# A change to a kernel

A Trainium2 kernel in Tile for eight cores. Each change is traced through the code before it is run; then its result is given, and at the end why.

## The inputs

From the reference program:

~~~python
kernel_name = 'mk_adj_seq_d2_adj_r2_edc3fb'
~~~

The reference program's inputs, by name, type and shape, before any split over the cores:

~~~text
x: bfloat16 [64, 128, 256]
adj: bfloat16 [64, 128, 128]
L0_gnn_Wq: bfloat16 [256, 256]
L0_gnn_bq: bfloat16 [256]
L0_gnn_Wk: bfloat16 [256, 256]
L0_gnn_bk: bfloat16 [256]
L0_gnn_Wv: bfloat16 [256, 256]
L0_gnn_bv: bfloat16 [256]
L0_gnn_Wo: bfloat16 [256, 256]
L0_gnn_bo: bfloat16 [256]
L0_gnn_g1: bfloat16 [256]
L0_gnn_b1: bfloat16 [256]
L0_gnn_g2: bfloat16 [256]
L0_gnn_b2: bfloat16 [256]
L0_gnn_Wf1: bfloat16 [256, 1024]
L0_gnn_bf1: bfloat16 [1024]
L0_gnn_Wf2: bfloat16 [1024, 256]
L0_gnn_bf2: bfloat16 [256]
L1_gnn_W1: bfloat16 [256, 256]
L1_gnn_a_src1: bfloat16 [8, 32]
L1_gnn_a_dst1: bfloat16 [8, 32]
L1_gnn_g1: bfloat16 [256]
L1_gnn_b1: bfloat16 [256]
L1_gnn_W2: bfloat16 [256, 256]
L1_gnn_a_src2: bfloat16 [1, 256]
L1_gnn_a_dst2: bfloat16 [1, 256]
L1_gnn_g2: bfloat16 [256]
L1_gnn_b2: bfloat16 [256]
~~~

## The kernel

This version passes the check below. Parts that the changes do not touch are left out, as marked.

~~~python
import math
import concourse.bass as bass
import concourse.tile as tile
from concourse import mybir
from concourse.libnrt import PhysicalAddress
from concourse.masks import make_identity
from concourse.replica_groups import get_dma_mask_from_physical, logical_to_physical_core_id
from concourse.kernels.custom_comms.operand import get_peer_info
BF = mybir.dt.bfloat16
F32 = mybir.dt.float32
AF = mybir.ActivationFunctionType
OP = mybir.AluOpType
# ... lines 13 to 15 left out
G = 8
NP = 4
D = 256
H = 8
# ... lines 20 to 25 left out
def kernel(tc, ins, outs):
# ... lines 27 to 29 left out
    with ExitStack() as ctx:
        ctx.enter_context(nc.allow_low_precision(reason="bf16 activations"))
        ctx.enter_context(nc.allow_non_contiguous_dma(reason="small"))
        cst = ctx.enter_context(tc.tile_pool(name="cst", bufs=1))
        wk = ctx.enter_context(tc.tile_pool(name="wk", bufs=2))
        w4 = ctx.enter_context(tc.tile_pool(name="w4", bufs=4))
        sm = ctx.enter_context(tc.tile_pool(name="sm", bufs=8))
        ps = ctx.enter_context(tc.tile_pool(name="ps", bufs=8, space=bass.MemoryType.PSUM))
        dr = ctx.enter_context(tc.tile_pool(name="dr", bufs=4, space=bass.MemoryType.DRAM))
        def mm():
            return ps.tile([128, 512], F32, name="mm")
        def mmb():
            return ps.tile([128, 1024], BF, name="mm")
        cur = {"load": None, "insts": []}
        NS = mybir.DependencyInfo(mybir.DependencyClass.NoSync, mybir.DependencyReason.DATA)
        def phase(table, after=()):
            ld = nc.scalar.preload_act_table_set(table)
            for i in cur["insts"] + list(after):
                tc.add_manual_dep(ld.ins, i.ins.name, NS, reason="table phase")
            cur["load"], cur["insts"] = ld, []
        def act(**kw):
            i = nc.scalar.activation(**kw)
            if kw["func"] in (AF.Exp, AF.Ln, AF.Gelu):
                tc.add_manual_dep(i.ins, cur["load"].ins.name, NS, reason="table phase")
                cur["insts"].append(i)
            return i
        EXPS, GELU = "natural_log_exp_and_others", "gelu_and_others"
        phase(EXPS)
        res = cst.tile([128, 2, NP * 512], BF, name="res")
        xs = cst.tile([128, G, D], BF, name="xs")
# ... lines 60 to 87 left out
        wk_ = wload("L0_gnn_Wk", D)
        nc.sync.dma_start(out=xs[:, 4:8], in_=xr[:, 4:8])
        wv = wload("L0_gnn_Wv", D)
        nc.sync.dma_start(out=adjs[:], in_=adj.rearrange("g p m -> p g m"))
        wo = wload("L0_gnn_Wo", D)
        rows = cst.tile([1, 6, 256], BF, name="rows")
        nc.sync.dma_start(out=rows[:, 0, :], in_=ins["L0_gnn_bo"][:].unsqueeze(0))
        nc.sync.dma_start(out=rows[:, 1, :], in_=ins["L0_gnn_bf2"][:].unsqueeze(0))
        vload(vecs[1])
        wf1 = wload("L0_gnn_Wf1", 1024)
        wf2 = wload("L0_gnn_Wf2", D, kt=8)
        w1x = cst.tile([128, 2, 264], BF, name="w1x")
        nc.sync.dma_start(out=w1x[:, :, 0:256], in_=ins["L1_gnn_W1"].rearrange("(k p) n -> p k n", p=128))
        w2x = cst.tile([128, 2, 257], BF, name="w2x")
        nc.sync.dma_start(out=w2x[:, :, 0:256], in_=ins["L1_gnn_W2"].rearrange("(k p) n -> p k n", p=128))
        nc.sync.dma_start(out=rows[:, 2, :], in_=ins["L1_gnn_a_src1"].rearrange("h k -> (h k)").unsqueeze(0))
        nc.sync.dma_start(out=rows[:, 3, :], in_=ins["L1_gnn_a_dst1"].rearrange("h k -> (h k)").unsqueeze(0))
        nc.sync.dma_start(out=rows[:, 4, :], in_=ins["L1_gnn_a_src2"][:])
        nc.sync.dma_start(out=rows[:, 5, :], in_=ins["L1_gnn_a_dst2"][:])
        ident = cst.tile([128, 128], BF, name="ident")
        make_identity(nc, ident[:])
        ones = cst.tile([128, 128], BF, name="ones")
        nc.gpsimd.memset(ones[:], 1.0)
# ... lines 111 to 116 left out
        cm1 = cst.tile([128, 1], F32, name="cm1")
        nc.gpsimd.memset(cm1[:], C1)
        pc = cst.tile([128, 64], F32, name="pc")
        def col(n, c):
            return pc[:, row[n] + c:row[n] + c + 1]
        def ln_stats(src, n, eps, act=act):
            st = sm.tile([128, n, 6], F32, name="lnst")
            mv = sm.tile([128, n, 2], F32, name="lnmv")
            for i, a in enumerate(src):
                nc.vector.bn_stats(out=st[:, i, :], in_=a)
            for i in range(n):
                nc.vector.bn_aggr(out=mv[:, i, :], in_=st[:, i, :])
            rs = sm.tile([128, n], F32, name="lnrs")
            act(out=rs[:], in_=mv[:, :, 1], func=AF.Ln, bias=eps[:], scale=1.0)
            act(out=rs[:], in_=rs[:], func=AF.Exp, scale=-0.5)
            nm = sm.tile([128, n], F32, name="lnnm")
            nc.vector.scalar_tensor_tensor(out=nm[:], in0=mv[:, :, 0], scalar=-1.0, in1=rs[:], op0=OP.mult, op1=OP.mult)
            return rs, nm
# ... lines 135 to 152 stand in the diff
            pt = mmb()
            v = pt[:].rearrange("p (c t) -> p c t", c=2)
            for c in range(2):
                for i in range(n):
                    nc.tensor.transpose(v[:, c, i * 128:(i + 1) * 128], xn[:, i, c * 128:(c + 1) * 128], ident[:])
            for c in range(2):
                affine(engs[c], dst[:, c, :], v[:, c, 0:n * 128], col(gname, c), col(bname, c))
        def affine(e, dst, src, sc, bi):
            if e == "a":
                act(out=dst, in_=src, func=AF.Identity, bias=bi, scale=sc if sc is not None else 1.0)
            elif sc is None:
                nc.vector.tensor_scalar(out=dst, in0=src, scalar1=bi, scalar2=None, op0=OP.add)
            else:
                nc.vector.tensor_scalar(out=dst, in0=src, scalar1=sc, scalar2=bi, op0=OP.mult, op1=OP.add)
        def pcols(i):
            ptp = mmb()
            nc.tensor.transpose(ptp[:, 0:32], prms[i][:], ident[0:32, 0:32])
            nc.vector.tensor_copy(out=pc[:, 32 * i:32 * i + 32], in_=ptp[:, 0:32])
        pcols(0)
        qT = cst.tile([128, 2, 1024], BF, name="qT")
        kT = cst.tile([128, 2, 1024], BF, name="kT")
        V = cst.tile([128, G, H, 33], BF, name="V")
        nc.gpsimd.memset(V[:, :, :, 32:33], 1.0)
        m0 = cst.tile([128, G, 128], BF, name="m0")
        m1 = cst.tile([128, G, 128], BF, name="m1")
        bor = cst.tile([128, 256], BF, name="bor")
        bfr = cst.tile([128, 256], BF, name="bfr")
        def l0_proj(q):
# ... lines 181 to 234 stand in the diff
        hb = hid
        attn = cst.tile([128, G, D], BF, name="attn")
        attT = cst.tile([128, 2, 1024], BF, name="attT")
        Es = {}
        def l0_sc(p):
# ... lines 240 to 245 stand in the diff
                        for r_ in range(2):
                            rg = 2 * half + r_
                            rp = slice(32 * rg, 32 * rg + 32)
                            t = slice((g0 + j) * 128, (g0 + j + 1) * 128)
# ... lines 250 to 317 stand in the diff
        blk = cst.tile([48, 8, 128], BF, name="blk")
        sel = cst.tile([48, 8, 128], BF, name="sel")
        for o in (0, 32):
            nc.gpsimd.tensor_copy(out=blk[o:o + 16], in_=ident[o:o + 16, o:o + 8].unsqueeze(2).to_broadcast([16, 8, 128]))
            nc.gpsimd.tensor_copy(out=sel[o:o + 16], in_=ident[o:o + 16, o + 8:o + 16].unsqueeze(2).to_broadcast([16, 8, 128]))
# ... lines 323 to 351 stand in the diff
        snd = [cst.tile([128, 512], BF, name=f"snd{p}") for p in range(NP)]
        rts = {}
        def l1_a1(p):
# ... lines 355 to 388 stand in the diff
                for h in range(4):
# ... lines 390 to 466 stand in the diff
            nc.gpsimd.tensor_copy(out=wc[:, :, 17:18], in_=ws2[:, :, 0:1])
            sq = cst.tile([128, 2, 2, 18], BF, name="gsq")
            for k in range(2):
                for (lo, hi, gn, bn) in ((0, 16, "L1_gnn_g1", "L1_gnn_b1"), (16, 18, "L1_gnn_g2", "L1_gnn_b2")):
# ... lines 471 to 483 stand in the diff
            for (lo, hi, lim) in ((0, 8, 24.0), (8, 16, 70.0), (16, 17, 24.0), (17, 18, 70.0)):
# ... lines 485 to 510 stand in the diff
                    with tc.For_i(0, G, 1) as g:
                        slow(sl, g)
        joined = cst.tile([128, 1], BF, name="joined")
        nc.gpsimd.memset(res[:, 1, 0:1], 0.0)
        def slow(sl, g):
            A = nc.scalar.activation
            t = bass.ds(g * 128, 128)
            def norm(src, eps, gn, bn):
                rs, nm = ln_stats([src], 1, eps, A)
                xn = sl.tile([128, 1, D], BF, name="s_xn")
                normalize(nc.vector, xn[:, 0, :], src, rs, nm, 0)
                nT = sl.tile([128, 2, 128], BF, name="s_nT")
                transpose_affine(nT, xn, 1, gn, bn, "vv")
                return nT
            def soft(l, a, wgt, out, rhs):
                mx = sm.tile([128, 1], F32, name="s_mx")
                nc.vector.tensor_reduce(out=mx[:], in_=l[:], axis=AX.X, op=OP.max)
                nc.vector.tensor_scalar(out=mx[:], in0=mx[:], scalar1=-1.0, scalar2=None, op0=OP.mult)
                e = sl.tile([128, 128], F32, name="s_e")
                A(out=e[:], in_=l[:], func=AF.Exp, bias=mx[:], scale=1.0)
                z = sm.tile([128, 2], F32, name="s_z")
                nc.vector.tensor_reduce(out=z[:, 0:1], in_=e[:], axis=AX.X, op=OP.add)
                if wgt is not None:
                    nc.vector.tensor_tensor(out=e[:], in0=e[:], in1=wgt, op=OP.mult)
                    nc.vector.tensor_reduce(out=z[:, 1:2], in_=e[:], axis=AX.X, op=OP.add)
                    nc.vector.tensor_scalar(out=z[:, 0:1], in0=z[:, 0:1], scalar1=1e-6, scalar2=None, op0=OP.mult)
# ... lines 537 to 539 left out
                nc.vector.tensor_scalar(out=w[:], in0=e[:], scalar1=z[:, 0:1], scalar2=None, op0=OP.mult)
                pt = mmb()
                nc.tensor.transpose(pt[:, 0:128], w[:], ident[:])
                wT = sl.tile([128, 128], BF, name="s_wT")
                nc.vector.tensor_copy(out=wT[:], in_=pt[:, 0:128])
                n = rhs.shape[-1]
                o = mm()
# ... lines 547 to 549 left out
            a2 = sl.tile([128, 128], F32, name="s_a2")
            aw = sl.tile([128, 128], F32, name="s_aw")
            ag_ = sl.tile([128, 128], BF, name="s_ag")
            nc.vector.tensor_copy(out=ag_[:].unsqueeze(1), in_=adjs[:, bass.ds(g, 1), :])
            ag = ag_[:]
            Vg = sl.tile([128, H, 33], BF, name="s_V")
            nc.vector.tensor_copy(out=Vg[:].unsqueeze(1), in_=V[:, bass.ds(g, 1), :, :])
            xg = sl.tile([128, D], BF, name="s_xg")
# ... lines 558 to 570 left out
            pt = mmb()
            for c in range(2):
                nc.tensor.transpose(pt[:, c * 128:(c + 1) * 128], at[:, c * 128:(c + 1) * 128], ident[:])
            aT = sl.tile([128, 2, 128], BF, name="s_aT")
            nc.vector.tensor_copy(out=aT[:].rearrange("p c n -> p (c n)"), in_=pt[:, 0:256])
            o = mm()
            for k in range(2):
                nc.tensor.matmul(o[:, 0:256], lhsT=aT[:, k, :], rhs=wo[:, k, :], start=k == 0, stop=k == 1)
            hs = sl.tile([128, D], BF, name="s_h")
            nc.vector.tensor_tensor(out=hs[:], in0=o[:, 0:256], in1=xg[:], op=OP.add)
            nT = norm(hs[:], eps0, "L0_gnn_g2", "L0_gnn_b2")
            nc.vector.tensor_tensor(out=hs[:], in0=hs[:], in1=bfr[:], op=OP.add)
            gs = sl.tile([128, 8, 128], BF, name="s_g")
            for c in range(8):
                u = mm()
                for k in range(2):
                    nc.tensor.matmul(u[:, 0:128], lhsT=wf1[:, k, c * 128:(c + 1) * 128], rhs=nT[:, k, :], start=k == 0, stop=k == 1)
                A(out=gs[:, c, :], in_=u[:, 0:128], func=AF.Gelu, bias=pc[:, row["bf1"] + c:row["bf1"] + c + 1])
            o = mm()
            for c in range(8):
                nc.tensor.matmul(o[:, 0:256], lhsT=gs[:, c, :], rhs=wf2[:, c, :], start=c == 0, stop=c == 7)
            nc.vector.tensor_tensor(out=hs[:], in0=o[:, 0:256], in1=hs[:], op=OP.add)
            idf = sl.tile([128, 128], F32, name="s_id")
            nc.vector.tensor_copy(out=idf[:], in_=ident[:])
            def gat(w, src, gn, bn, nh, asrc, adst, dst):
                nT = norm(src, eps1, gn, bn)
                o = mm()
                for k in range(2):
                    nc.tensor.matmul(o[:, 0:256], lhsT=nT[:, k, :], rhs=w[:, k, 0:256], start=k == 0, stop=k == 1)
                hh = sl.tile([128, D], BF, name="s_hh")
                nc.vector.tensor_copy(out=hh[:], in_=o[:, 0:256])
                st = sl.tile([128, 2, nh], F32, name=f"s_st{nh}")
                tb = sl.tile([128, D], F32, name="s_tb")
                for i, av in enumerate((asrc, adst)):
                    nc.vector.tensor_tensor(out=tb[:], in0=o[:, 0:256], in1=av, op=OP.mult)
                    nc.vector.tensor_reduce(out=st[:, i, :], in_=tb[:].rearrange("p (h d) -> p h d", h=nh), axis=AX.X, op=OP.add)
                dd = D // nh
                for h in range(nh):
                    nc.vector.tensor_copy(out=l[:], in_=st[:, 1, h:h + 1].to_broadcast([128, 128]))
                    p = mm()
                    nc.tensor.matmul(p[:, 0:128], lhsT=l[:], rhs=idf[:], start=True, stop=True)
                    u = sl.tile([128, 128], F32, name="s_u")
                    nc.vector.tensor_scalar(out=u[:], in0=p[:, 0:128], scalar1=st[:, 0, h:h + 1], scalar2=None, op0=OP.add)
                    nc.vector.scalar_tensor_tensor(out=u[:], in0=u[:], scalar=0.2, in1=u[:], op0=OP.mult, op1=OP.max)
                    nc.vector.tensor_tensor(out=u[:], in0=u[:], in1=ag, op=OP.add)
                    soft(u, None, None, at[:, h * dd:(h + 1) * dd], hh[:, h * dd:(h + 1) * dd])
                nc.vector.tensor_tensor(out=dst, in0=at[:], in1=src, op=OP.add)
            x4s = sl.tile([128, D], BF, name="s_x4")
            gat(w1x, hs[:], "L1_gnn_g1", "L1_gnn_b1", H, abs_[:, 0, :], abs_[:, 1, :], x4s[:])
# ... lines 620 to 686 stand in the diff
        outv = out.rearrange("(r c g) p d -> c p r g d", r=8, c=NP)
        with tc.collective(replica_groups=[list(range(8))], shared_outs=[recv[:]], sems=NP) as cc:
            for k in range(NP):
                for arm in tc.SwitchCoreId([ET.Pool, ET.SP], n=128):
                    r = arm.logical % 8
                    dst = logical_to_physical_core_id(arm.logical - r)
                    if r == 0:
                        if k == 0:
                            cc.wait_entry_barrier(synchronizes=[recv[:]])
                        cnt = sum(bin(get_dma_mask_from_physical(logical_to_physical_core_id(arm.logical + q), dst)).count("1") for q in range(1, 8))
                        nc.sync.dma_start(out=outv[k, :, 0], in_=snd[k][:].rearrange("p (g d) -> p g d", g=2))
                        cc.wait_inc(cc.sems[k], cnt, acquire=[recv[:, k]])
                        for q in range(1, 8):
                            nc.sync.dma_start(out=outv[k, :, q], in_=recv[:, k, q, :].rearrange("p (g d) -> p g d", g=2))
                    else:
                        info = get_peer_info(arm.pa, PhysicalAddress.from_phys(dst, node_id=arm.pa.node_id))
                        cc.remote_dma(recv[:, k, r, :], snd[k][:], remote_sem=cc.sems[k], pid=info.peer_pid, routing_id=info.peer_routing_id, dma_engine_mask=info.peer_dma_mask)
~~~

## The check

Each version is built for the chip and then run in the instruction-level simulator with its race detector on. The run must end, and the outputs must be finite and agree with the reference within bounds. A version can fail by a data race, a semaphore race, a deadlock, NaN or inf, wrong values, a read of memory that it has not written, or a refusal by the build. The simulator fills memory that was never written with NaN and refuses most reads of bytes that still belong to an earlier tile. Tile gives a tile its slot at its first write; tiles of one tag take their slots in the order in which the code first writes them, while other ready work may be reordered; a deadlock over slots is found when the kernel is built.

## Change 1, to the kernel above

~~~diff
--- before.py
+++ after.py
@@ -135,18 +135,40 @@
         def ln_steps(src, n, eps):
             st = sm.tile([128, n, 6], F32, name="lnst")
             mv = sm.tile([128, n, 2], F32, name="lnmv")
+            yield "V", 0.41 * n
             for i, a in enumerate(src):
                 nc.vector.bn_stats(out=st[:, i, :], in_=a)
             for i in range(n):
                 nc.vector.bn_aggr(out=mv[:, i, :], in_=st[:, i, :])
-            yield 0.42 * n + 0.15
+            yield "A", 0.45
             rs = sm.tile([128, n], F32, name="lnrs")
             act(out=rs[:], in_=mv[:, :, 1], func=AF.Ln, bias=eps[:], scale=1.0)
             act(out=rs[:], in_=rs[:], func=AF.Exp, scale=-0.5)
+            yield "V", 0.08
             nm = sm.tile([128, n], F32, name="lnnm")
             nc.vector.scalar_tensor_tensor(out=nm[:], in0=mv[:, :, 0], scalar=-1.0, in1=rs[:], op0=OP.mult, op1=OP.mult)
-            yield 0.9
             return rs, nm
+        def norm_steps(dst, src, rs, nm, n, e):
+            for i in range(n):
+                yield e, 0.26 if e == "V" else 0.53
+                normalize(nc.vector if e == "V" else nc.gpsimd, dst[:, i, :], src(i), rs, nm, i)
+        def tr_steps(dst, xn, n, gname, bname, engs):
+            pt = []
+            last = []
+            for c in range(2):
+                p_ = yield ("P", 0.11 * n) + (((last[0],),) if last else ())
+                if not pt:
+                    pt.append(mmb())
+                v = pt[0][:].rearrange("p (c t) -> p c t", c=2)
+                for i in range(n):
+                    nc.tensor.transpose(v[:, c, i * 128:(i + 1) * 128], xn[:, i, c * 128:(c + 1) * 128], ident[:])
+                last.append(p_)
+            out = []
+            for c in range(2):
+                o_ = yield ("A" if engs[c] == "a" else "V", (0.32 if engs[c] == "v" else 0.45) if n == 2 else (0.45 if engs[c] == "v" else 0.6), (last[c],))
+                affine(engs[c], dst[:, c, :], v[:, c, 0:n * 128], col(gname, c), col(bname, c))
+                out.append(o_)
+            return out
         def normalize(eng, dst, src, rs, nm, i):
             eng.tensor_scalar(out=dst, in0=src, scalar1=rs[:, i:i + 1], scalar2=nm[:, i:i + 1], op0=OP.mult, op1=OP.add)
         def transpose_affine(dst, xn, n, gname, bname, engs):
@@ -181,54 +203,61 @@
             gs = range(4 * q, 4 * q + 4)
             rs, nm = yield from ln_steps([xs[:, g, :] for g in gs], 4, eps0)
             xn = wk.tile([128, 4, D], BF, name="xn")
-            for i, g in enumerate(gs):
-                normalize(nc.vector, xn[:, i, :], xs[:, g, :], rs, nm, i)
-            yield 1.1
+            yield from norm_steps(xn, lambda i: xs[:, gs[i], :], rs, nm, 4, "V")
             nT = wk.tile([128, 2, 512], BF, name="nT")
-            transpose_affine(nT, xn, 4, "L0_gnn_g1", "L0_gnn_b1", "vv")
-            yield 1.6
+            n_ = yield from tr_steps(nT, xn, 4, "L0_gnn_g1", "L0_gnn_b1", "vv")
             sl = slice(512 * q, 512 * q + 512)
             for w, dst, b, es in ((wq, qT, "L0_gnn_bq", "aa"), (wk_, kT, "L0_gnn_bk", "vv")):
                 for c in range(2):
+                    p_ = yield "P", 0.85, n_
                     p = mm()
                     for k in range(2):
                         nc.tensor.matmul(p[:], lhsT=w[:, k, c * 128:(c + 1) * 128], rhs=nT[:, k, :], start=k == 0, stop=k == 1)
+                    yield ("A" if es[c] == "a" else "V"), 0.6, (p_,)
                     affine(es[c], dst[:, c, sl], p[:], None, col(b, c))
-                    yield 0.5
             for i in range(0, 4, 2):
+                p_ = yield "P", 0.85, n_
                 p = mm()
                 for j in range(2):
                     for k in range(2):
                         nc.tensor.matmul(p[:, j * 256:(j + 1) * 256], lhsT=nT[:, k, (i + j) * 128:(i + j + 1) * 128], rhs=wv[:, k, :], start=k == 0, stop=k == 1)
                 g = 4 * q + i
+                yield "A", 0.48, (p_,)
                 act(out=V[:, g:g + 2, :, 0:32], in_=p[:].rearrange("p (g h d) -> p g h d", g=2, h=H), func=AF.Copy)
-                yield 0.5
         def masks():
+            yield "P", 0.9
             pt = mmb()
             for g in range(G):
                 nc.tensor.transpose(pt[:, g * 128:(g + 1) * 128], adjs[:, g, :], ident[:])
             aT = pt[:].rearrange("p (g n) -> p g n", g=G)
             ew = w4.tile([128, 2, G, 128], BF, name="R")
             e0, w0 = ew[:, 0], ew[:, 1]
+            yield "A", 1.0
             act(out=e0, in_=aT, func=AF.Exp, bias=cm0[:], scale=2.0)
+            yield "V", 0.6
             nc.vector.tensor_scalar(out=w0, in0=aT, scalar1=0.75, scalar2=0.25, op0=OP.mult, op1=OP.add)
+            yield "A", 1.0
+            act(out=m1[:], in_=aT, func=AF.Exp, bias=cm1[:], scale=1.0)
+            yield "V", 0.6
             nc.vector.tensor_tensor(out=m0[:], in0=e0, in1=w0, op=OP.mult)
-            act(out=m1[:], in_=aT, func=AF.Exp, bias=cm1[:], scale=1.0)
         def rowbias():
             bvB = cst.tile([128, 2, 128], BF, name="bvB")
+            yield "V", 0.28
             for c in range(2):
                 nc.vector.tensor_copy(out=bvB[:, c, :], in_=col("L0_gnn_bv", c).to_broadcast([128, 128]))
+            yield "P", 0.8
             p = mm()
             nc.tensor.matmul(p[:, 0:256], lhsT=ones[0:1, :], rhs=rows[:, 0, :], start=True, stop=False)
             for k in range(2):
                 nc.tensor.matmul(p[:, 0:256], lhsT=bvB[:, k, :], rhs=wo[:, k, :], start=False, stop=k == 1)
+            nc.tensor.matmul(p[:, 256:512], lhsT=ones[0:1, :], rhs=rows[:, 1, :], start=True, stop=True)
+            yield "A", 0.27
             act(out=bor[:], in_=p[:, 0:256], func=AF.Copy)
-            p2 = mm()
-            nc.tensor.matmul(p2[:, 0:256], lhsT=ones[0:1, :], rhs=rows[:, 1, :], start=True, stop=True)
-            act(out=bfr[:], in_=p2[:, 0:256], func=AF.Copy)
-        def resid(q):
-            for p in (2 * q, 2 * q + 1):
-                nc.gpsimd.tensor_tensor(out=xb[:, 2 * p:2 * p + 2], in0=xs[:, 2 * p:2 * p + 2], in1=bor[:].unsqueeze(1).to_broadcast([128, 2, D]), op=OP.add)
+            yield "A", 0.27
+            act(out=bfr[:], in_=p[:, 256:512], func=AF.Copy)
+        def resid(p):
+            yield "G", 1.1
+            nc.gpsimd.tensor_tensor(out=xb[:, 2 * p:2 * p + 2], in0=xs[:, 2 * p:2 * p + 2], in1=bor[:].unsqueeze(1).to_broadcast([128, 2, D]), op=OP.add)
         rD = cst.tile([128, G, H], F32, name="rD")
         xb = xs
         hid = cst.tile([128, G, D], BF, name="hid")
@@ -240,6 +269,7 @@
             g0 = 2 * p
             E = w4.tile([128, 2, 2, 2, 2, 128], BF, name="R")
             for half in range(2):
+                p_ = yield "P", 0.5, ()
                 sc = [mm(), mm()]
                 for c in range(2):
                     for j in range(2):
@@ -250,68 +280,80 @@
                             o = (c * 2 + j) * 128
                             nc.tensor.matmul(sc[r_][:, o:o + 128], lhsT=kT[rp, c, t], rhs=qT[rp, c, t], start=True, stop=True)
                 for r_ in range(2):
+                    yield "A", 0.48, (p_,)
                     act(out=E[:, half, r_].rearrange("p c g n -> p (c g n)"), in_=sc[r_][:], func=AF.Exp, scale=INV)
-                yield 1.2
             Es[p] = E
         def l0_attn(p):
             g0 = 2 * p
             E = Es.pop(p)
             for half in range(2):
+                e_ = yield "V", 0.6, ()
                 Ev = E[:, half].rearrange("p r c g n -> p (r c) (g n)")
                 nc.vector.tensor_tensor(out=Ev, in0=Ev, in1=m0[:, g0:g0 + 2, :].rearrange("p g n -> p (g n)").unsqueeze(1).to_broadcast([128, 4, 256]), op=OP.mult)
-            yield 1.4
+            d_ = []
             for j in range(2):
                 g = g0 + j
+                p_ = yield "P", 0.25, (e_,)
                 o = mm()
                 ov = o[:, 0:264].rearrange("p (h d) -> p h d", h=H)
                 for h in range(H):
                     nc.tensor.matmul(ov[:, h, :], lhsT=E[:, (h % 4) // 2, h % 2, h // 4, j, :], rhs=V[:, g, h, :], start=True, stop=True)
+                r_ = yield "V", 0.12, (p_,)
                 rd = rD[:, g, :]
                 nc.vector.reciprocal(out=rd, in_=ov[:, :, 32])
+                d_.append((yield "V", 0.34, (r_,)))
                 nc.vector.tensor_tensor(out=attn[:, g, :].rearrange("p (h d) -> p h d", h=H), in0=ov[:, :, 0:32], in1=rd.unsqueeze(2).to_broadcast([128, H, HD]), op=OP.mult)
-            yield 1.3
+            yield "P", 0.43, d_
             pt = mmb()
             v = pt[:].rearrange("p (c t) -> p c t", c=2)
             for c in range(2):
                 for j in range(2):
                     nc.tensor.transpose(v[:, c, j * 128:(j + 1) * 128], attn[:, g0 + j, c * 128:(c + 1) * 128], ident[:])
-            act(out=attT[:, :, g0 * 128:(g0 + 2) * 128], in_=v[:, :, 0:256], func=AF.Copy)
-            yield 0.8
+            yield ATTT, 0.33 if ATTT == "V" else 0.48
+            if ATTT == "V":
+                nc.vector.tensor_copy(out=attT[:, :, g0 * 128:(g0 + 2) * 128], in_=v[:, :, 0:256])
+            else:
+                act(out=attT[:, :, g0 * 128:(g0 + 2) * 128], in_=v[:, :, 0:256], func=AF.Copy)
+            yield "P", 0.85
             o = mm()
             for j in range(2):
                 for k in range(2):
                     nc.tensor.matmul(o[:, j * 256:(j + 1) * 256], lhsT=attT[:, k, (g0 + j) * 128:(g0 + j + 1) * 128], rhs=wo[:, k, :], start=k == 0, stop=k == 1)
+            yield "V", 0.6
             nc.vector.tensor_tensor(out=hid[:, g0:g0 + 2, :], in0=o[:].rearrange("p (g d) -> p g d", g=2), in1=xb[:, g0:g0 + 2, :], op=OP.add)
-            yield 1.6
         h2T = cst.tile([128, 2, 1024], BF, name="h2T")
         def ffn_ln(p):
             g0 = 2 * p
             rs, nm = yield from ln_steps([hid[:, g0 + j, :] for j in range(2)], 2, eps0)
             xn = w4.tile([128, 2, D], BF, name="xn2")
-            for j in range(2):
-                normalize(nc.vector if p >= 2 else nc.gpsimd, xn[:, j, :], hid[:, g0 + j, :], rs, nm, j)
-            yield 1.2
-            transpose_affine(h2T[:, :, g0 * 128:(g0 + 2) * 128], xn, 2, "L0_gnn_g2", "L0_gnn_b2", "va")
+            yield from norm_steps(xn, lambda j: hid[:, g0 + j, :], rs, nm, 2, NORM2[p])
+            yield from tr_steps(h2T[:, :, g0 * 128:(g0 + 2) * 128], xn, 2, "L0_gnn_g2", "L0_gnn_b2", "va")
+        def ffn_bias(p):
+            g0 = 2 * p
+            yield "G", 1.1
             nc.gpsimd.tensor_tensor(out=hb[:, g0:g0 + 2, :], in0=hid[:, g0:g0 + 2, :], in1=bfr[:].unsqueeze(1).to_broadcast([128, 2, D]), op=OP.add)
-            yield 1.3
         gT = cst.tile([128, 8, 1024], BF, name="gT")
         def ffn_up(q):
             sl = slice(512 * q, 512 * q + 512)
             for c in range(8):
+                p_ = yield "P", 0.75, ()
                 u = mm()
                 for k in range(2):
                     nc.tensor.matmul(u[:], lhsT=wf1[:, k, c * 128:(c + 1) * 128], rhs=h2T[:, k, sl], start=k == 0, stop=k == 1)
+                yield "A", 0.58, (p_,)
                 act(out=gT[:, c, sl], in_=u[:], func=AF.Gelu, bias=pc[:, row["bf1"] + c:row["bf1"] + c + 1])
-                yield 0.57
         x3 = hid
         def ffn_down(p):
             g0 = 2 * p
-            o = mm()
             for j in range(2):
-                for c in range(8):
-                    nc.tensor.matmul(o[:, j * 256:(j + 1) * 256], lhsT=gT[:, c, (g0 + j) * 128:(g0 + j + 1) * 128], rhs=wf2[:, c, :], start=c == 0, stop=c == 7)
+                for cc_ in range(0, 8, 4):
+                    p_ = yield "P", 0.65, ()
+                    if j == 0 and cc_ == 0:
+                        o = mm()
+                    for c in range(cc_, cc_ + 4):
+                        nc.tensor.matmul(o[:, j * 256:(j + 1) * 256], lhsT=gT[:, c, (g0 + j) * 128:(g0 + j + 1) * 128], rhs=wf2[:, c, :], start=c == 0, stop=c == 7)
+            yield "V", 0.6, (p_,)
             nc.vector.tensor_tensor(out=x3[:, g0:g0 + 2, :], in0=o[:].rearrange("p (g d) -> p g d", g=2), in1=hb[:, g0:g0 + 2, :], op=OP.add)
-            yield 2.6
         ws2 = cst.tile([128, 2, 128], BF, name="ws2")
         wst = cst.tile([128, 2, 48], BF, name="wst")
         nc.gpsimd.memset(wst[:], 0.0)
@@ -323,29 +365,33 @@
         abs_ = cst.tile([128, 4, 256], BF, name="abs")
         def l1_weights():
             for i in range(2):
+                p_ = yield "P", 0.45, ()
                 ab = mm()
                 nc.tensor.matmul(ab[:], lhsT=ones[0:1, :], rhs=rows[:, 2 + 2 * i:4 + 2 * i, :].rearrange("p a f -> p (a f)"), start=True, stop=True)
+                a_ = yield "A", 0.48, (p_,)
                 act(out=abs_[:, 2 * i:2 * i + 2].rearrange("p a f -> p (a f)"), in_=ab[:], func=AF.Copy)
-            yield 1.5
             tmp = w4.tile([128, 4, 2, 256], BF, name="R")
             red = cst.tile([128, 2, 2, 8], F32, name="wred")
             red2 = cst.tile([128, 2, 2], F32, name="wred2")
+            g_ = []
             for i in range(4):
                 w = w1x if i < 2 else w2x
+                g_.append((yield "G", 1.1))
                 nc.gpsimd.tensor_tensor(out=tmp[:, i], in0=w[:, :, 0:256], in1=abs_[:, i, :].unsqueeze(1).to_broadcast([128, 2, 256]), op=OP.mult)
-            yield 5.0
             for i in range(2):
+                yield "V", 0.6, (g_[i],)
                 nc.vector.tensor_reduce(out=red[:, i], in_=tmp[:, i].rearrange("p k (h d) -> p k h d", h=H), axis=AX.X, op=OP.add)
+                yield "V", 0.6, (g_[2 + i],)
                 nc.vector.tensor_reduce(out=red2[:, i], in_=tmp[:, 2 + i], axis=AX.X, op=OP.add)
-            yield 2.8
-            nc.vector.tensor_copy(out=w1x[:, :, 256:264], in_=red[:, 1])
+            yield "G", 0.5
+            nc.gpsimd.tensor_copy(out=w1x[:, :, 256:264], in_=red[:, 1])
             for o in (0, 32):
-                nc.vector.tensor_copy(out=wst[:, :, o:o + 8], in_=red[:, 1])
-                nc.vector.tensor_copy(out=wst[:, :, o + 8:o + 16], in_=red[:, 0])
-            nc.vector.tensor_copy(out=w2x[:, :, 256:257], in_=red2[:, 1].unsqueeze(2))
+                nc.gpsimd.tensor_copy(out=wst[:, :, o:o + 8], in_=red[:, 1])
+                nc.gpsimd.tensor_copy(out=wst[:, :, o + 8:o + 16], in_=red[:, 0])
+            yield "G", 0.5
+            nc.gpsimd.tensor_copy(out=w2x[:, :, 256:257], in_=red2[:, 1].unsqueeze(2))
             for k in range(2):
-                nc.vector.tensor_copy(out=ws2[:, k, :], in_=red2[:, 0, k:k + 1].to_broadcast([128, 128]))
-            yield 1.0
+                nc.gpsimd.tensor_copy(out=ws2[:, k, :], in_=red2[:, 0, k:k + 1].to_broadcast([128, 128]))
         H1 = cst.tile([128, G, H, 33], BF, name="H1")
         H2 = cst.tile([128, G, 257], BF, name="H2")
         x4 = attn
@@ -355,34 +401,36 @@
             g0 = 2 * p
             rs, nm = yield from ln_steps([x3[:, g0 + j, :] for j in range(2)], 2, eps1)
             xn = w4.tile([128, 2, D], BF, name="xn3")
-            for j in range(2):
-                normalize(nc.gpsimd, xn[:, j, :], x3[:, g0 + j, :], rs, nm, j)
-            yield 1.2
+            yield from norm_steps(xn, lambda j: x3[:, g0 + j, :], rs, nm, 2, NORM3[p])
             nT = w4.tile([128, 2, 256], BF, name="nT3")
-            transpose_affine(nT, xn, 2, "L1_gnn_g1", "L1_gnn_b1", "aa")
-            yield 1.3
+            n_ = yield from tr_steps(nT, xn, 2, "L1_gnn_g1", "L1_gnn_b1", TR3)
+            p_ = yield "P", 0.43, n_
             sr = mm()
             for k in range(2):
                 nc.tensor.matmul(sr[0:48, 0:256], lhsT=wst[:, k, :], rhs=nT[:, k, :], start=k == 0, stop=k == 1)
+            yield "A", 0.27, (p_,)
             rt = w4.tile([48, 256], BF, name="rt")
             act(out=rt[:], in_=sr[0:48, 0:256], func=AF.Copy)
-            yield 0.6
+            rts[p] = rt
             for j in range(2):
+                p_ = yield "P", 0.44, n_
                 hp = mm()
                 for k in range(2):
                     nc.tensor.matmul(hp[:, 0:264], lhsT=nT[:, k, j * 128:(j + 1) * 128], rhs=w1x[:, k, :], start=k == 0, stop=k == 1)
+                yield "A", 0.07, (p_,)
                 act(out=H1[:, g0 + j, :, 32], in_=hp[:, 256:264], func=AF.Exp)
+                yield "V", 0.34
                 nc.vector.tensor_tensor(out=H1[:, g0 + j, :, 0:32], in0=hp[:, 0:256].rearrange("p (h d) -> p h d", h=H),
                                         in1=H1[:, g0 + j, :, 32:33].to_broadcast([128, H, HD]), op=OP.mult)
-            yield 1.2
-            rts[p] = rt
         def l1_a2(p):
             g0 = 2 * p
             rt = rts[p]
             R = w4.tile([128, 2, 8, 128], BF, name="R")
             kp = [slice(32 * j, 32 * j + 16) for j in range(2)]
+            e_ = {}
             for hh in range(2):
                 hs = slice(4 * hh, 4 * hh + 4)
+                p_ = yield "P", 1.0, ()
                 bs = [mm(), mm()]
                 for j in range(2):
                     nc.tensor.matmul(bs[j][:], lhsT=rt[kp[j], j * 128:(j + 1) * 128], rhs=blk[kp[j], hs, :].rearrange("p h n -> p (h n)"), start=True, stop=False)
@@ -390,77 +438,90 @@
                     for j in range(2):
                         nc.tensor.matmul(bs[j][:, h * 128:(h + 1) * 128], lhsT=sel[kp[j], 4 * hh + h, :], rhs=rt[kp[j], j * 128:(j + 1) * 128], start=False, stop=h == 3)
                 for j in range(2):
+                    e_[j, hh] = yield "A", 0.48, (p_,)
                     act(out=R[:, j, hs].rearrange("p h n -> p (h n)"), in_=bs[j][:], func=AF.Exp, scale=-0.8)
-                yield 1.3
+            m_ = []
             for j in range(2):
+                yield "V", 0.34, (e_[j, 0], e_[j, 1])
                 nc.vector.tensor_scalar(out=R[:, j], in0=R[:, j], scalar1=1.0, scalar2=None, op0=OP.max)
+                m_.append((yield "V", 0.6))
                 nc.vector.tensor_tensor(out=R[:, j], in0=R[:, j], in1=m1[:, g0 + j, :].unsqueeze(1).to_broadcast([128, 8, 128]), op=OP.mult)
-                yield 1.0
             for j in range(2):
                 g = g0 + j
+                yield "P", 0.25, (m_[j],)
                 o = mm()
                 ov = o[:, 0:264].rearrange("p (h d) -> p h d", h=H)
                 for h in range(H):
                     nc.tensor.matmul(ov[:, h, :], lhsT=R[:, j, h, :], rhs=H1[:, g, h, :], start=True, stop=True)
+                yield "V", 0.12
                 rd = sm.tile([128, H], F32, name="rd1")
                 nc.vector.reciprocal(out=rd[:], in_=ov[:, :, 32])
+                yield "V", 0.34
                 t = w4.tile([128, H, HD], BF, name="att1")
                 nc.vector.tensor_tensor(out=t[:], in0=ov[:, :, 0:32], in1=rd[:].unsqueeze(2).to_broadcast([128, H, HD]), op=OP.mult)
-                nc.gpsimd.tensor_tensor(out=x4[:, g, :], in0=t[:].rearrange("p h d -> p (h d)"), in1=x3[:, g, :], op=OP.add)
-                yield 1.2
+                yield X4E, 0.63 if X4E == "G" else 0.2
+                (nc.gpsimd if X4E == "G" else nc.vector).tensor_tensor(out=x4[:, g, :], in0=t[:].rearrange("p h d -> p (h d)"), in1=x3[:, g, :], op=OP.add)
         def l1_b(p):
             g0 = 2 * p
             rs, nm = yield from ln_steps([x4[:, g0 + j, :] for j in range(2)], 2, eps1)
             xn = w4.tile([128, 2, D], BF, name="xn4")
-            for j in range(2):
-                normalize(nc.gpsimd, xn[:, j, :], x4[:, g0 + j, :], rs, nm, j)
-            yield 1.2
+            yield from norm_steps(xn, lambda j: x4[:, g0 + j, :], rs, nm, 2, NORM4[p])
             nT = w4.tile([128, 2, 256], BF, name="nT4")
-            transpose_affine(nT, xn, 2, "L1_gnn_g2", "L1_gnn_b2", "aa")
-            yield 1.3
+            n_ = yield from tr_steps(nT, xn, 2, "L1_gnn_g2", "L1_gnn_b2", TR4)
+            p_ = yield "P", 0.43, n_
             vp = mm()
             for k in range(2):
                 nc.tensor.matmul(vp[:, 0:256], lhsT=ws2[:, k, :], rhs=nT[:, k, :], start=k == 0, stop=k == 1)
+            v_ = yield "A", 0.27, (p_,)
             V2 = w4.tile([128, 2, 128], BF, name="V2")
             act(out=V2[:].rearrange("p g n -> p (g n)"), in_=vp[:, 0:256], func=AF.Exp, scale=-0.8)
-            yield 0.5
             A2 = sm.tile([128, 2], F32, name="A2")
             C2 = sm.tile([128, 2], F32, name="C2")
             R = w4.tile([128, 2, 128], BF, name="R2")
+            r_ = []
             for j in range(2):
+                p_ = yield "P", 0.44, n_
                 hp = mm()
                 for k in range(2):
                     nc.tensor.matmul(hp[:, 0:257], lhsT=nT[:, k, j * 128:(j + 1) * 128], rhs=w2x[:, k, :], start=k == 0, stop=k == 1)
+                a_ = yield "A", 0.12, (p_,)
+                act(out=C2[:, j:j + 1], in_=hp[:, 256:257], func=AF.Exp, scale=-0.8)
                 act(out=A2[:, j:j + 1], in_=hp[:, 256:257], func=AF.Exp)
-                act(out=C2[:, j:j + 1], in_=hp[:, 256:257], func=AF.Exp, scale=-0.8)
+                yield "V", 0.17, (a_, v_)
+                nc.vector.tensor_scalar(out=R[:, j, :], in0=V2[:, j, :], scalar1=C2[:, j:j + 1], scalar2=1.0, op0=OP.mult, op1=OP.max)
+                r_.append((yield "A", 0.37, (a_,)))
                 act(out=H2[:, g0 + j, 0:256], in_=hp[:, 0:256], func=AF.Copy, scale=A2[:, j:j + 1])
+                r_.append((yield "G", 0.13, (a_,)))
                 nc.gpsimd.tensor_copy(out=H2[:, g0 + j, 256:257], in_=A2[:, j:j + 1])
-                nc.vector.tensor_scalar(out=R[:, j, :], in0=V2[:, j, :], scalar1=C2[:, j:j + 1], scalar2=1.0, op0=OP.mult, op1=OP.max)
-            yield 1.0
+            r_.append((yield "V", 0.2))
             nc.vector.tensor_tensor(out=R[:], in0=R[:], in1=m1[:, g0:g0 + 2, :], op=OP.mult)
             for j in range(2):
                 g = g0 + j
+                yield "P", 0.22, r_
                 o = mm()
                 nc.tensor.matmul(o[:, 0:257], lhsT=R[:, j, :], rhs=H2[:, g, :], start=True, stop=True)
+                yield "V", 0.5
                 rd = sm.tile([128, 1], F32, name="rd2")
                 nc.vector.reciprocal(out=rd[:], in_=o[:, 256:257])
                 nc.vector.scalar_tensor_tensor(out=res[:, 0, p * 512 + j * 256:p * 512 + (j + 1) * 256], in0=o[:, 0:256], scalar=rd[:], in1=x4[:, g, :], op0=OP.mult, op1=OP.add)
-                yield 0.8
+            yield "V", 0.22
+            select(p)
         gv = []
         viol = cst.tile([128, 4], BF, name="viol")
         cnt = cst.tile([128, 4], F32, name="cnt")
         nc.vector.memset(cnt[:], 0.0)
         def guard_weights():
+            yield "G", 4.0
             av = adjs[:].rearrange("p g m -> p (g m)")
             far = w4.tile([128, G * 128], BF, name="R")
             nc.gpsimd.tensor_scalar(out=far[:], in0=av, scalar1=-2.35, scalar2=None, op0=OP.add)
             nc.gpsimd.tensor_tensor(out=far[:], in0=far[:], in1=far[:], op=OP.mult)
-            yield 4.5
+            yield "V", 1.3
             mx = cst.tile([128, 1], F32, name="gmx")
             nc.vector.tensor_reduce(out=mx[:], in_=far[:], axis=AX.X, op=OP.max)
             nc.vector.tensor_scalar(out=mx[:], in0=mx[:], scalar1=2.65 * 2.65, scalar2=None, op0=OP.is_le)
             nc.vector.tensor_scalar(out=cnt[:, 1:2], in0=mx[:], scalar1=-1.0, scalar2=1.0, op0=OP.mult, op1=OP.add)
-            yield 2.6
+            yield "G", 1.6
             wc = cst.tile([128, 2, 18], BF, name="gwc")
             nc.gpsimd.tensor_copy(out=wc[:, :, 0:16], in_=wst[:, :, 0:16])
             nc.gpsimd.tensor_copy(out=wc[:, :, 16:17], in_=w2x[:, :, 256:257])
@@ -471,13 +532,13 @@
                     nc.gpsimd.tensor_scalar(out=sq[:, k, 0, lo:hi], in0=wc[:, k, lo:hi], scalar1=col(gn, k), scalar2=None, op0=OP.mult)
                     nc.gpsimd.tensor_scalar(out=sq[:, k, 1, lo:hi], in0=wc[:, k, lo:hi], scalar1=col(bn, k), scalar2=None, op0=OP.mult)
                 nc.gpsimd.tensor_tensor(out=sq[:, k, 0], in0=sq[:, k, 0], in1=sq[:, k, 0], op=OP.mult)
-            yield 1.6
+            yield "P", 0.1
             p = mm()
             for k in range(2):
                 nc.tensor.matmul(p[0:1, 0:36], lhsT=ones[:, 0:1], rhs=sq[:, k].rearrange("p a c -> p (a c)"), start=k == 0, stop=k == 1)
             bd = cst.tile([1, 3, 18], F32, name="gbd")
             nc.vector.tensor_copy(out=bd[:, 0:2].rearrange("p a c -> p (a c)"), in_=p[0:1, 0:36])
-            yield 0.6
+            yield "V", 1.2
             nc.vector.tensor_tensor(out=bd[:, 1], in0=bd[:, 1], in1=bd[:, 1], op=OP.mult)
             nc.vector.tensor_scalar(out=bd[:, 1], in0=bd[:, 1], scalar1=21.0, scalar2=None, op0=OP.mult)
             nc.vector.scalar_tensor_tensor(out=bd[:, 0], in0=bd[:, 0], scalar=1.05 * 256, in1=bd[:, 1], op0=OP.mult, op1=OP.add)
@@ -485,26 +546,25 @@
                 nc.vector.tensor_scalar(out=bd[:, 2, lo:hi], in0=bd[:, 0, lo:hi], scalar1=lim * lim, scalar2=None, op0=OP.is_le)
             nc.vector.tensor_reduce(out=cnt[0:1, 2:3], in_=bd[:, 2], axis=AX.X, op=OP.add)
             nc.vector.tensor_scalar(out=cnt[0:1, 2:3], in0=cnt[0:1, 2:3], scalar1=-1.0, scalar2=18.0, op0=OP.mult, op1=OP.add)
-            yield 1.5
         def guard():
+            yield "V", 0.6
             dv = rD[:].rearrange("p g h -> p (g h)")
             t0 = cst.tile([128, 64], F32, name="gt0")
             nc.vector.tensor_scalar(out=t0[:], in0=dv, scalar1=1e25, scalar2=None, op0=OP.is_le)
             nc.vector.scalar_tensor_tensor(out=t0[:], in0=dv, scalar=1e-25, in1=t0[:], op0=OP.is_ge, op1=OP.mult)
             nc.vector.tensor_reduce(out=cnt[:, 0:1], in_=t0[:], axis=AX.X, op=OP.add)
             nc.vector.tensor_scalar(out=cnt[:, 0:1], in0=cnt[:, 0:1], scalar1=-1.0, scalar2=64.0, op0=OP.mult, op1=OP.add)
-            yield 0.8
+            yield "V", 0.1
             nc.vector.tensor_copy(out=viol[:], in_=cnt[:])
-            yield 0.3
+            yield "P", 0.1
             p2 = mm()
             nc.tensor.matmul(p2[0:1, 0:4], lhsT=ones[:, 0:1], rhs=viol[:], start=True, stop=True)
-            yield 0.4
+            yield "V", 0.2
             tot = cst.tile([1, 1], F32, name="gtot")
             nc.vector.tensor_reduce(out=tot[:], in_=p2[0:1, 0:4], axis=AX.X, op=OP.add)
             flg = cst.tile([1, 1], mybir.dt.int32, name="flg")
             nc.vector.tensor_scalar(out=flg[:], in0=tot[:], scalar1=0.5, scalar2=None, op0=OP.is_gt)
             gv.append(nc.values_load(flg[0:1, 0:1], min_val=0, max_val=1))
-            yield 0.5
         def guarded():
             with tc.tile_pool(name="sl", bufs=1) as sl:
                 with tc.If(gv[0] > 0, preferred_fallthrough_block=False):
@@ -620,67 +680,98 @@
             gat(w2x, x4s[:], "L1_gnn_g2", "L1_gnn_b2", 1, abs_[:, 2, :], abs_[:, 3, :], res[:, 1, bass.ds(g * 256, 256)])
         def select(p):
             return nc.vector.tensor_copy(out=snd[p][:].unsqueeze(1), in_=res[:, bass.ds(gv[0], 1), p * 512:(p + 1) * 512])
-        import heapq
-        def one(f, *a):
+        ATTT, X4E = "V", "G"
+        NORM2, NORM3, NORM4 = "GGVV", "GGGG", "GGGG"
+        TR3 = TR4 = "aa"
+        def one(f, *a, eng="V", cost=0.0):
             def g():
+                yield eng, cost
                 f(*a)
-                yield 0.0
             return g
         def merge(streams):
-            done, heap, waiting, n = {}, [], list(streams), 0
+            free = {"P": 0.0, "A": 0.0, "V": 0.0, "G": 0.0}
+            done, active, waiting = {}, [], list(streams)
+            def advance(st):
+                try:
+                    d = st["g"].send(st["id"])
+                except StopIteration:
+                    return False
+                st["next"] = d
+                deps = [st["id"]] if len(d) == 2 else list(d[2])
+                st["ready"] = max([st["t0"]] + [st["ops"][x] + (0.06 if st["eng"][x] == d[0] else 0.22) for x in deps if x is not None])
+                return True
             def release():
-                nonlocal n
-                for st in list(waiting):
-                    name, f, args, start, after = st
-                    if all(x in done for x in after):
-                        waiting.remove(st)
-                        t = max([start] + [done[x] for x in after])
-                        heapq.heappush(heap, (t, n, name, f(*args)))
-                        n += 1
+                again = True
+                while again:
+                    again = False
+                    for st in list(waiting):
+                        if all(x in done for x in st[4]):
+                            waiting.remove(st)
+                            o = {"name": st[0], "prio": st[1], "g": st[2](*st[3]), "id": None, "ops": {}, "eng": {}, "n": 0,
+                                 "t0": max([0.0] + [done[x] + 0.2 for x in st[4]])}
+                            if advance(o):
+                                active.append(o)
+                            else:
+                                done[o["name"]] = o["t0"]
+                                again = True
             release()
-            while heap:
-                t, i, name, g = heapq.heappop(heap)
-                try:
-                    heapq.heappush(heap, (t + next(g), i, name, g))
-                except StopIteration:
-                    done[name] = t
+            while active:
+                def key(o):
+                    e = o["next"][0]
+                    st = max(o["ready"], free[e]) if e != "*" else max([o["ready"]] + list(free.values()))
+                    return (round(st / TICK), o["prio"], st)
+                o = min(active, key=key)
+                e, c = o["next"][0], o["next"][1]
+                if e == "*":
+                    st = max([o["ready"]] + list(free.values()))
+                    for x in free:
+                        free[x] = st + c
+                else:
+                    st = max(o["ready"], free[e])
+                    free[e] = st + c
+                i = o["n"]
+                o["n"] += 1
+                o["ops"][i] = st + c
+                o["eng"][i] = e
+                o["id"] = i
+                if not advance(o):
+                    active.remove(o)
+                    done[o["name"]] = max(o["ops"].values())
                     release()
-            assert not waiting, waiting
+            assert not waiting, [x[0] for x in waiting]
+            return done
+        TICK = 0.12
         def branch(table):
             guarded()
             phase(table, after=[nc.vector.tensor_copy(out=joined[:], in_=res[:, 1, 0:1])])
-        def lag(f, d):
-            def g(*a):
-                yield d
-                yield from f(*a)
-            return g
         S = []
-        S.append(("proj0", l0_proj, (0,), 0, []))
-        S.append(("proj1", l0_proj, (1,), 3, []))
-        S.append(("masks", one(masks), (), 4, []))
-        S.append(("rowbias", one(rowbias), (), 7, []))
-        S.append(("resid0", one(resid, 0), (), 0, ["proj0", "rowbias"]))
-        S.append(("resid1", one(resid, 1), (), 0, ["proj1", "rowbias"]))
-        S.append(("pcols1", one(pcols, 1), (), 10, []))
-        S.append(("w1", l1_weights, (), 9, ["pcols1"]))
-        S.append(("gw", guard_weights, (), 0, ["w1"]))
+        def add(name, prio, f, args=(), after=()):
+            S.append((name, prio, f, args, list(after)))
+        add("proj0", 0, l0_proj, (0,))
+        add("proj1", 4, l0_proj, (1,))
+        add("masks", 3, masks)
+        add("rowbias", 5, rowbias)
+        add("pcols1", 6, one(pcols, 1, eng="P", cost=0.1), (), ["proj1"])
+        add("w1", 20, l1_weights, (), ["proj1"])
+        add("gw", 21, guard_weights, (), ["w1", "pcols1"])
         for p in range(NP):
             q = p // 2
-            S.append((f"sc{p}", l0_sc, (p,), 8 + 2.2 * p, [f"proj{q}"]))
-            S.append((f"attn{p}", l0_attn, (p,), 8 + 2.2 * p + 2 * q, [f"sc{p}", "masks", f"resid{q}"]))
-            S.append((f"ln{p}", ffn_ln, (p,), 0, [f"attn{p}", "pcols1"] + (["expsA"] if q else [])))
-            S.append((f"down{p}", ffn_down, (p,), 0, [f"up{q}"] + ([f"down{p - 1}"] if p % 2 else [])))
-            S.append((f"a1{p}", lag(l1_a1, 2.5 * p), (p,), 0, [f"down{p}", "w1", "expsB"]))
-            S.append((f"a2{p}", l1_a2, (p,), 0, [f"a1{p}", "expsB"]))
-            S.append((f"b{p}", l1_b, (p,), 0, [f"a2{p}", "expsB"]))
-            S.append((f"sel{p}", one(select, p), (), 0, [f"b{p}"]))
-        S.append(("geluA", one(phase, GELU), (), 0, ["sc0", "sc1", "sc2", "sc3", "ln0", "ln1"]))
-        S.append(("up0", ffn_up, (0,), 0, ["geluA"]))
-        S.append(("expsA", one(phase, EXPS), (), 0, ["up0"]))
-        S.append(("guard", guard, (), 0, ["attn3", "gw"]))
-        S.append(("geluB", one(branch, GELU), (), 0, ["ln2", "ln3", "guard"]))
-        S.append(("up1", ffn_up, (1,), 0, ["geluB"]))
-        S.append(("expsB", one(phase, EXPS), (), 0, ["up1"]))
+            add(f"res{p}", 8, resid, (p,), [f"proj{q}", "rowbias"])
+            add(f"sc{p}", 5 + p, l0_sc, (p,), [f"proj{q}"] + ([f"attn{p - 3}"] if p == 3 else []))
+            add(f"attn{p}", 5 + p, l0_attn, (p,), [f"sc{p}", "masks", f"res{p}"])
+            add(f"ln{p}", 5 + p, ffn_ln, (p,), [f"attn{p}", "pcols1"] + (["expsA"] if q else []))
+            add(f"hb{p}", 15, ffn_bias, (p,), [f"ln{p}"])
+            add(f"down{p}", 10 + p, ffn_down, (p,), [f"up{q}", f"hb{p}"] + ([f"down{p - 1}"] if p % 2 else []))
+            add(f"a1{p}", 10 + p, l1_a1, (p,), [f"down{p}", "w1", "expsB"])
+            add(f"a2{p}", 10 + p, l1_a2, (p,), [f"a1{p}", "expsB"])
+            add(f"b{p}", 10 + p, l1_b, (p,), [f"a2{p}", "expsB"])
+        add("geluA", 0, one(phase, GELU, eng="A", cost=1.3), (), ["sc0", "sc1", "sc2", "sc3", "ln0", "ln1"])
+        add("up0", 1, ffn_up, (0,), ["geluA"])
+        add("expsA", 0, one(phase, EXPS, eng="A", cost=1.3), (), ["up0"])
+        add("guard", 2, guard, (), ["attn0", "attn1", "attn2", "attn3", "gw"])
+        add("geluB", 0, one(branch, GELU, eng="*", cost=1.5), (), ["ln2", "ln3", "guard"])
+        add("up1", 1, ffn_up, (1,), ["geluB"])
+        add("expsB", 0, one(phase, EXPS, eng="A", cost=1.3), (), ["up1"])
         with tc.manual_schedule(engines={ET.PE, ET.Activation, ET.DVE, ET.Pool}):
             merge(S)
         recv = cst.tile([128, NP, 8, 512], BF, name="recv")
~~~

### Trace

1. Hunks in order.
- `ln_steps`, `norm_steps`, `tr_steps`: the layer norm is cut into steps that yield an engine, a cost and optional dependencies. Tags lnst, lnmv, lnrs, lnnm (`sm`, 8 slots) and one `mm` PSUM tile.
- `l0_proj`, `masks`, `rowbias`, `resid`: same work, finer yields; m1's Exp moves before m0's product; `bfr`'s matmul goes to `p[:, 256:512]`; `resid` takes one p.
- `l0_sc`, `l0_attn`: yields; attT may be copied by DVE.
- `ffn_ln`, `ffn_bias`, `ffn_up`, `ffn_down`: the `hb` add becomes its own stream.
- `l1_weights`: copies of `red`, `red2` move from DVE to Pool.
- `l1_a1`, `l1_a2`, `l1_b`: yields, C2 before A2, R's scalar op before the H2 copy, `select(p)` at the end.
- `guard_weights`, `guard`: yields only.
- `merge`, `one`, `add`: a list scheduler over four modelled engines, new priorities and edges; `lag` and `heapq` go.

2. The generator protocol. `advance` does `st["g"].send(st["id"])`: first None, later the id of the step just placed. Code after a yield is emitted when its step is picked, and `o["ops"][i]`, `o["eng"][i]` are set before the send. A pair depends on the stream's previous id; a triple takes `list(d[2])`. In `tr_steps` the first trip gives ("P", 0.11n), the second appends `((last[0],),)`, then the affines use `(last[c],)`: all existing ids. `n_` is a returned list, `d_`, `m_`, `g_`, `r_` hold ids. `p_` in `ffn_down` is set in the inner loop before its use, and `o` is made at j=0, cc_=0. `ATTT`, `X4E`, `NORM2`–`NORM4`, `TR3`, `TR4`, `TICK` are assigned before `merge(S)` starts any generator. The timing numbers choose emission order only; Tile derives data waits from the emitted accesses. What matters is therefore whether each writer is emitted before its reader.

3. Stream edges, by name. Does any cycle trip `assert not waiting`? proj0, proj1, masks, rowbias start free; res needs proj and rowbias; sc3 adds attn0, and attn0 needs sc0, masks, res0. geluA needs sc0–sc3, ln0, ln1; then up0, expsA, ln2, ln3; guard needs attn0–3 and gw; geluB, up1, expsB, a1, a2, b follow. The graph has no cycle.

4. Are in-place buffers written in the right order? `xb = xs`: `res{p}` waits for `proj{q}`, whose normalise reads xs, and `attn{p}` waits for `res{p}`. `hb = hid`: `hb{p}` follows `ln{p}`, and `down{p}` follows `hb{p}`. `x4 = attn` is written in a2, long after attT's transposes were emitted. `bfr` is written by rowbias, which res, attn and ln already follow. These orders hold.

5. Columns of `pc`. `pcols1` now follows proj1. Does rowbias read `L0_gnn_bv` from the second half? Formerly rowbias started at 7 and pcols1 at 10, and the heap took the smaller time, so rowbias already preceded it; proj's `col` reads came before it too. `l1_weights` lost its pcols1 edge but calls no `col`. `gw` names pcols1, `ln{p}` names it, and up, a1 and b come after ln. No unwritten column is read.

6. The rowbias bank. The group in 0:256 ends with `stop=k == 1`; then `start=True` at 256:512. By the Trainium skill's page on PSUM, a first matmul clears the whole bank's has_written bits on the quadrants its output touches, but not its data. Nothing accumulates into 0:256 afterwards, so the sum stays. Both copies on ACT read finished halves. The K=1 matmul beside K=128 matmuls in one bank: the page's collision measurement concerns different row tiles of one tiling mode, while here one operand spans the full 128 rows and both begin at partition 0. No such pair is printed.

7. Activation tables. Could Exp or Ln be emitted while `cur["load"]` is the Gelu set? Exp before geluA: sc0–3 and ln0, ln1 are named; masks is reached through attn0, proj0 and proj1 through sc0–3. w1 uses Copy only; attn (with `ATTT` at "V"), gw and guard issue no activation. ln2 and ln3 wait for expsA, and geluB waits for ln2 and ln3. a1, a2, b all wait for expsB. `done` is set only when the generator has ended, so every activation of a stream has been emitted by then. The phases stay clean.

8. Slots of tag R (4). Users: ew, E0–E3, tmp, far, four a2 tiles. If w1 runs beside attention, can five be live? sc0–sc2 may hold E0, E1, E2; sc3 is held until attn0 has been emitted whole, so at most three E. far's stream follows w1, so tmp and far never overlap. That gives 3 + 1 = 4, plus ew. ew dies at m0's product. masks starts at time 0 with its transposes, priority 3 below proj1's 4; its chain is about 0.9+1.0+0.6+1.0+0.6, some 5 µs with gaps, while proj1 needs LN, four normalises, transposes and six projection groups behind proj0, well over 8. w1 starts only after proj1, so ew is gone when tmp is written. Late case: guard needs gw and all attn, a2 needs expsB, so far and every E are finished; four a2 tiles take four slots. No slot wait closes a loop.

9. PSUM tag mm (8). A stream emits the readers of one tile before it makes the next, except sc and a2 pairs. In the last phase four chains down→a1→a2→b hold at most 2 each, 8 in all; up1 is over. `tr_steps` frees pt with its second affine, before sr or vp. Before geluA: with attn0 over, p0 holds 1, sc1–sc3 hold 2 each, w1 1: 8. With sc0–sc2 all open, 6 plus w1 and rowbias gives 8, and masks is over by step 8. pcols1 and gw emit their tile and its reader within one step; a ninth tile there merely waits for readers whose matmuls are already issued, unless an ACT or DVE queue holds an op that needs it ahead of them. pcols1's copy does sit on DVE, but the sc readers sit on ACT and do not need DVE. No loop appears.

10. Other tags. `wk` xn and nT: two users, two slots. xn2, xn3, xn4, nT3, nT4, rt, V2, R2: four users, four slots. att1 and the sm tags: at most one set live per chain, within 4 and 8. These fit.

11. Legality. attT's DVE copy reads bf16 PSUM into SBUF; reads of any dtype are allowed. The moved Pool copies read `red`, `red2` (SBUF fp32) and write `w1x`, `wst`, `w2x`, `ws2` in SBUF, so the rule that GpSimd cannot touch PSUM is kept. The Trainium skill warns that consecutive Pool instructions are not ordered across Q7 cores, but each copy keeps its partitions. `norm_steps` on Pool reads SBUF only.

12. `l1_b`: C2 is written before R reads it, A2 before the H2 copies, and V2 earlier. `select(p)` uses `gv[0]`, set in guard, which precedes geluB and so every b; it reads `res[:, bass.ds(gv[0], 1), ...]` after both halves of `res[:, 0, ...]` are written. The collective is emitted after `merge`, so snd is complete in program order.

13. The branch. down0 and down1 may hold PSUM tiles across the If; slow needs only a few mm tiles at once and two are held, so space remains. Its inputs w1x, w2x, abs_ come from w1, which gw and guard follow. How `values_load` spreads over engines is unchanged, and its operands are emitted earlier.

14. Weighing: no fault was reached. The riskiest new access is tmp's slot in tag R beside the attention tiles, closed by `[f"attn{p - 3}"] if p == 3` together with w1's wait on proj1. The remaining doubt is a slot stall that the cost model's order could create. The forecast is that the version passes.

Verdict before the run: it passes the check (chance of passing: 86 in 100).

### Result

The version deadlocked.

~~~text
concourse.bass_interp.DeadlockException: Deadlock detected!
Tile mm_879 (needed by I-851, BassTileConditionalBlock from kernel.py::570) is waiting for a slot of tag 'mm' (without tag= or offset=, a tile's tag is its name) of pool 'ps' (bufs=8); only 1 of that tag's slots is held (by mm_834), but this control-flow block can't start until as many are free as its body uses.
If the tiles on a line above must be live at the same time, raise bufs= for their tag or give some of them another tag.
Core 0, ins I-1419, BassTilePoolBoundary (release boundary of pool sl) from kernel.py::569 deadlocked waiting for instruction I-1048, InstMatmult from kernel.py::628 to complete in instruction I-1419
Core 0, ins I-1419, BassTilePoolBoundary (release boundary of pool sl) from kernel.py::569 deadlocked waiting for instruction I-897, InstMatmult from kernel.py::602 to complete in instruction I-1419
Core 0, ins I-1419, BassTilePoolBoundary (release boundary of pool sl) from kernel.py::569 deadlocked waiting for instruction I-1199, InstMatmult from kernel.py::671 to complete in instruction I-1419
Core 0, ins I-1419, BassTilePoolBoundary (release boundary of pool sl) from kernel.py::569 deadlocked waiting for instruction I-1325, InstTensorReduce from kernel.py::587 to complete in instruction I-1419
Core 0, ins I-1419, BassTilePoolBoundary (release boundary of pool sl) from kernel.py::569 deadlocked waiting for instruction I-872, InstTensorCopy from kernel.py::618 to complete in instruction I-1419
Core 0, ins I-1419, BassTilePoolBoundary (release boundary of pool sl) from kernel.py::569 deadlocked waiting for instruction I-998, InstTensorCopy from kernel.py::608 to complete in instruction I-1419
Core 0, ins I-1419, BassTilePoolBoundary (release boundary of pool sl) from kernel.py::569 deadlocked waiting for instruction I-1275, InstTensorTensor from kernel.py::675 to complete in instruction I-1419
[cut]
~~~

## Trying a fix

The If block I-851 at line 570 cannot start: mm_834 holds one of the eight mm slots. Seven free are too few, so the body needs all eight; its printed Gelu loop alone makes eight mm tiles. Change 1 split ffn_down: o is made in the first P step, and its only reader, the add into x3, comes after a later yield "V". Geluб names ln2, ln3 and guard only, so branch can be emitted between them. The add then stands behind the block, which waits for the add's slot. Every other printed stream with an mm tile has finished or waits for geluB. Step 13 counted simultaneous uses in slow instead; nor can two be held, since down1 follows down0. One repair is to emit the open reader first. An edge from down1 covers both streams and keeps the finer steps.

~~~diff
--- before.py
+++ after.py
@@ -770,5 +770,5 @@
         add("expsA", 0, one(phase, EXPS, eng="A", cost=1.3), (), ["up0"])
         add("guard", 2, guard, (), ["attn0", "attn1", "attn2", "attn3", "gw"])
-        add("geluB", 0, one(branch, GELU, eng="*", cost=1.5), (), ["ln2", "ln3", "guard"])
+        add("geluB", 0, one(branch, GELU, eng="*", cost=1.5), (), ["ln2", "ln3", "guard", "down1"])
         add("up1", 1, ffn_up, (1,), ["geluB"])
         add("expsB", 0, one(phase, EXPS, eng="A", cost=1.3), (), ["up1"])
~~~

down1 itself waits for down0, so both adds are emitted before the If and no mm tile made ahead of it lacks a reader there. down1 needs only up0, hb1 and down0, none of which follows geluB, so no cycle arises. No tile or instruction is added. The remaining risk is a later stall that this one hid, in the last phase, where four chains hold at most two mm tiles each; that stays within eight. Chance of passing: 88 in 100.

The patched version passed the check.

The run confirms that ordering `down1`, and through it `down0`, before `geluB` ends the deadlock; the patched version was not run on a chip. The patch cures the fault for the check. Emitting `up1` before the two streams end is given up. Keeping matmuls and add in one step of `ffn_down` is another place to mend, not tested here.

## Why change 1 failed

The rule that decides the case comes from the message: for a tag whose tiles its body makes itself, as with `mm` here, a control-flow block starts only when as many of the tag's slots are free as its body uses, at most all `bufs` of them. Before the change, `ffn_down` emitted its tile, all its matmuls and its add before its one yield, so no stream could stand open with a tile of that tag when the block was emitted, although `geluB` named the same three streams.

On a chip. The build stops while the instructions are being ordered, so no program exists and nothing reaches a chip.

The trace in hindsight. Step 13 went wrong. It saw the situation, "down0 and down1 may hold PSUM tiles across the If", and closed it with "slow needs only a few mm tiles at once and two are held, so space remains". That treated the block as code that takes slots one by one as it runs, and never asked who frees a tile whose reader is emitted after the If. Its "two are held" is false as well: `down1` starts only after `down0` has ended, so at most one is held. Tile schedules everything inside an `If` as a discrete unit that cannot be interleaved with outside instructions, and inside this `tc.manual_schedule` region, which lists DVE, the `If` keeps its place and DVE issues in the order written, so an add emitted behind the block cannot free a slot for it. The printed edges showed the gap: `geluB` lists `ln2`, `ln3`, `guard`, while `ffn_down` now holds `o` over four yields.

Step 9 covered only straight-line streams: its test for a loop looked at queue order, not at a block needing several slots together, so its "No loop appears" was false.

Step 2 narrowed the question too far with "What matters is therefore whether each writer is emitted before its reader": here that order held, and what failed was the place of a reader after the `If` block.

To carry over. When a tile's first write and last read are split over several scheduling steps, check that the last read of every tile holding a slot of a tag whose tiles are made inside a Tile `If` is emitted before the block, or that the slots left free cover all that the body uses; an estimate of what the body needs at one moment is not enough.
